# A change to a kernel

A Trainium2 kernel in Tile for eight cores. Each change is traced through the code before it is run; then its result is given, and at the end why.

## The inputs

From the reference program:

~~~python
kernel_name = 'mk_adj_preln_d1_adj_256_335a5b'
_drawn_inputs = setup_float32
def setup_float32(seed: int = 0):
    np.random.seed(seed)
    _w = jnp.asarray
    def _rec_inputs():
        import jax
        import jax.numpy as jnp
        _gk = jax.random.key(0)
        x = -0.000929 + 1 * jax.random.normal(jax.random.fold_in(_gk, 1), (8192, 256), jnp.float32)
        _a = jax.random.bernoulli(jax.random.fold_in(_gk, 2), 0.00390625, (8192, 8192))
        _a = jnp.logical_or(_a, jnp.eye(8192, dtype=bool))
        _af = _a.astype(jnp.float32)
        _af = _af * jax.random.uniform(jax.random.fold_in(_gk, 3), (8192, 8192), jnp.float32, 0.05, 1)
        adj = _af
        return x, adj
    x, adj = _rec_inputs()
    def _L0_gnn_setup():
        import jax, jax.numpy as jnp
        import numpy as np
        N = 4096
        IN = 256
        H = 8
        D = 32
        ALPHA = 0.2
        key = jax.random.key(0)
        ks = jax.random.split(key, 9)
        xav = lambda k, sh: jax.random.normal(k, sh, jnp.float32) * np.float32(np.sqrt(2.0 / (sh[0] + sh[-1])))
        return {'x': jax.random.normal(ks[0], (N, IN), jnp.float32), 'adj_matrix': jax.random.uniform(ks[1], (N, N), jnp.float32), 'W': xav(ks[2], (H * D, IN)), 'We': xav(ks[3], (H, 1)), 'be': jnp.zeros((H,), jnp.float32), 'a_src': xav(ks[4], (H, D)), 'a_dst': xav(ks[5], (H, D)), 'Wr': xav(ks[6], (H * D, IN)), 'br': jnp.zeros((H * D,), jnp.float32)}
    _L0_gnn_all = _L0_gnn_setup()
    _L0_gnn_in = {k: v for k, v in _L0_gnn_all.items() if k in ('W', 'We', 'be', 'a_src', 'a_dst', 'Wr', 'br', )}
    del _L0_gnn_all
    return {
        "x": x,
        "adj": adj,
        "L0_gnn_W": _L0_gnn_in["W"],
        "L0_gnn_We": _L0_gnn_in["We"],
        "L0_gnn_be": _L0_gnn_in["be"],
        "L0_gnn_a_src": _L0_gnn_in["a_src"],
        "L0_gnn_a_dst": _L0_gnn_in["a_dst"],
        "L0_gnn_Wr": _L0_gnn_in["Wr"],
        "L0_gnn_br": _L0_gnn_in["br"],
    }
def setup_float32(seed=0):
    import zlib
    import numpy as np
    out = dict(_drawn_inputs(seed))
    spreads = {'L0_gnn_be': (0.0, 0.8), 'L0_gnn_br': (0.0, 0.1)}
    factors = {'L0_gnn_We': 3.947, 'L0_gnn_a_src': 2.776}
    for name, (base, spread) in spreads.items():
        noise = np.random.default_rng([zlib.crc32(name.encode()), seed]).standard_normal(out[name].shape)
        drawn = base * np.exp(spread * noise) if base else spread * noise
        out[name] = jnp.asarray(drawn.astype(out[name].dtype))
    for name, factor in factors.items():
        out[name] = (out[name] * factor).astype(out[name].dtype)
    return out
def setup_inputs():
    return {k: jnp.asarray(v).astype(jnp.bfloat16) for k, v in setup_float32(0).items()}
~~~

## The kernel

This version passes the check below.

~~~python
import collections
import contextlib
import concourse.bass as bass
from concourse import mybir
BF = mybir.dt.bfloat16
F16 = mybir.dt.float16
F32 = mybir.dt.float32
U32 = mybir.dt.uint32
ACT = mybir.ActivationFunctionType
ALU = mybir.AluOpType
AX = mybir.AxisListType
NCORE = 8
N = 8192
R = N // NCORE
NT = R // 128
F = 256
H = 8
D = 32
FH = F + H
TW = FH
PW = F + 2 * H
NP = 32
GQ = 4
HP = NP // GQ
KR = 36
KL = 40
L = 56
KO = L - KR
CG = KR - KO
NS = NP + KR
NFL = 64 + CG + 2
BIG = 1.0e30
FMIN = 1.17549435e-38
def input_shard_spec():
    return {
        "x": (("core_a", "core_b", "hbm"), None),
        "adj": (("core_a", "core_b", "hbm"), None),
    }
def kernel(tc, ins, outs):
    nc = tc.nc
    x, adj = ins["x"], ins["adj"]
    W, We, be = ins["L0_gnn_W"], ins["L0_gnn_We"], ins["L0_gnn_be"]
    a_src, a_dst = ins["L0_gnn_a_src"], ins["L0_gnn_a_dst"]
    Wr, br = ins["L0_gnn_Wr"], ins["L0_gnn_br"]
    out = outs[0]
    groups = [list(range(NCORE))]
    table = nc.dram_tensor("node_table", [N, TW], BF)
    oall = nc.dram_tensor("out_all", [NT, NCORE, 128, F], BF)
    xrd = nc.dram_tensor("residual", [NT, 128, F], F32)
    lbounce = nc.dram_tensor("lbounce", [NT, 128 * NP], F16)
    adjv = adj[:, :].rearrange("(t p) c -> p t c", p=128)
    outer = contextlib.ExitStack()
    es = contextlib.ExitStack()
    with outer, es:
        cst = outer.enter_context(tc.sbuf_pool(name="cst", bufs=1))
        pad = es.enter_context(tc.sbuf_pool(name="pad", bufs=3))
        pc = es.enter_context(tc.sbuf_pool(name="pc", bufs=2))
        pO = es.enter_context(tc.sbuf_pool(name="pO", bufs=1))
        ET = mybir.EngineType
        with tc.manual_schedule(engines={ET.Pool}):
            ident = cst.tile([128, 128], BF, name="ident")
            nc.gpsimd.memset(ident[:], 0.0)
            nc.gpsimd.affine_select(out=ident[:], in_=ident[:], compare_op=ALU.not_equal, fill=1.0, base=0,
                                    pattern=[[-1, 128]], channel_multiplier=1)
            hmask = cst.tile([128, 2, H], BF, name="hmask")
            nc.gpsimd.memset(hmask[:], 1.0)
            nc.gpsimd.affine_select(out=hmask[:], in_=hmask[:], compare_op=ALU.is_ge, fill=0.0, base=0,
                                    pattern=[[128, 2], [-D, H]], channel_multiplier=1)
            nc.gpsimd.affine_select(out=hmask[:], in_=hmask[:], compare_op=ALU.is_ge, fill=0.0, base=D - 1,
                                    pattern=[[-128, 2], [D, H]], channel_multiplier=-1)
            pks = []
            for hf in range(2):
                pk = cst.tile([128, 4096], U32, name=f"pk{hf}")
                nc.gpsimd.iota(pk[:], pattern=[[1024, 4], [1, 8], [8, 128]], base=hf * 4096, channel_multiplier=0)
                pks.append(pk)
        w_f = cst.tile([128, H], F32, name="w_f")
        id16 = cst.tile([128, 128], F16, name="id16")
        wI = cst.tile([128, H, 128], BF, name="wI")
        w_bf = cst.tile([128, H], BF, name="w_bf")
        nc.scalar.dma_start(out=w_bf[:], in_=We[:, :].rearrange("h o -> o h").to_broadcast([128, H]))
        with tc.manual_schedule(engines={ET.Pool}):
            nc.gpsimd.tensor_copy(w_f[:], w_bf[:])
            nc.gpsimd.tensor_copy(id16[:], ident[:])
            for h in range(H):
                nc.gpsimd.tensor_scalar(wI[:, h, :], ident[:], w_f[:, h:h + 1], None, op0=ALU.mult)
        pcol_i = cst.tile([128, 2], mybir.dt.int32, name="pcol_i")
        nc.gpsimd.iota(pcol_i[:], pattern=[[1, 2]], base=0, channel_multiplier=8)
        pcol = cst.tile([128, 2], F32, name="pcol")
        nc.vector.tensor_copy(pcol[:], pcol_i[:])
        ones1 = cst.tile([1, 128], BF, name="ones1")
        nc.vector.memset(ones1[:], 1.0)
        onec = cst.tile([128, 1], BF, name="onec")
        nc.vector.memset(onec[:], 1.0)
        s_hl = cst.tile([128, NT, 2, H], BF, name="s_hl")
        T = cst.tile([128, NCORE, NT * TW], BF, name="T")
        pD = es.enter_context(tc.sbuf_pool(name="pD", bufs=4))
        early = contextlib.ExitStack()
        pE = early.enter_context(tc.sbuf_pool(name="pE", bufs=8))
        a_early = []
        def load(t, i, pool):
            a_in = pool.tile([128, 2048], BF, name="a_in")
            nc.sync.dma_start(out=a_in[:], in_=adjv[:, t, i * 2048:(i + 1) * 2048])
            return a_in
        lists, gds, jfs, a_next = {}, {}, {}, []
        fl = cst.tile([128, NFL], F32, name="fl")
        nc.gpsimd.memset(fl[:], 0.0)
        def load_piece(t, c):
            a_in = a_next.pop(0) if a_next else pad.tile([128, 1024], BF, name="a_pc")
            nc.sync.dma_start(out=a_in[:], in_=adjv[:, t, c * 1024:(c + 1) * 1024])
            return a_in
        def pack_piece(c, a_in):
            hi = pks[c // 4][:].bitcast(BF).rearrange("p (c two) -> p c two", two=2)[:, :, 1]
            c0 = (c % 4) * 1024
            nc.scalar.activation(hi[:, c0:c0 + 1024], a_in, ACT.Relu)
        def top(s, cands):
            c0 = s % 32 * 128
            nc.vector.max(cands[:, s, :], pks[s // 32][:].bitcast(F32)[:, c0:c0 + 128])
        pend = collections.deque()
        def fill(n):
            for _ in range(min(n, len(pend))):
                pend.popleft()()
        def merge(t, cands):
            sl = pc.tile([128, NP + KL], F32, name="sl", bufs=8)
            res = pc.tile([128, 168], F32, name="res", bufs=1)
            lu = pc.tile([128, NP], U32, name="lu")
            lf = pc.tile([128, NP], F16, name="lf")
            c4 = cands[:].rearrange("p (a b) k -> p a b k", b=2)
            V = nc.vector
            do = pend.append
            do(lambda: V.tensor_tensor(res[:, 0:32], c4[:, :, 0, 0], c4[:, :, 1, 0], op=ALU.min))
            do(lambda: V.tensor_copy(res[:, 32:160].rearrange("p (k s) -> p k s", k=2),
                                     cands[:].rearrange("p s k -> p k s")[:, 1:3, :]))
            do(lambda: V.max(res[:, 160:168], cands[:, :, 3:8]))
            do(lambda: V.tensor_tensor(fl[:, 0:64], fl[:, 0:64], cands[:, :, 7], op=ALU.max))
            do(lambda: V.tensor_tensor(sl[:, 0:NP], c4[:, :, 0, 0], c4[:, :, 1, 0], op=ALU.max))
            def round_max(r):
                return lambda: V.max(sl[:, NP + 8 * r:NP + 8 * r + 8], res[:])
            def round_drop(r):
                return lambda: V.match_replace(res[:], sl[:, NP + 8 * r:NP + 8 * r + 8], res[:], 0.0)
            extra = [
                lambda: V.tensor_scalar(lu[:], sl[:, 0:NP].bitcast(U32), 0x3F9, None, op0=ALU.bitwise_and),
                lambda: V.tensor_copy(lf[:], lu[:]),
                lambda: nc.scalar.dma_start(out=lbounce[t, :].rearrange("(g p s) -> p g s", g=GQ, p=128),
                                            in_=lf[:].rearrange("p (g s) -> p g s", g=GQ)),
            ]
            do(lambda: V.tensor_tensor(fl[:, NFL - 1:NFL], fl[:, NFL - 1:NFL], res[:, 167:168], op=ALU.max))
            for r in range(KL // 8):
                do(round_max(r))
                if r < KL // 8 - 1:
                    if extra:
                        do(extra.pop(0))
                    do(round_drop(r))
            pend.extend(extra)
            if t % 2:
                do(lambda: V.tensor_copy(res[:, 0:KR], sl[:, NP:NS][:, ::-1]))
            do(lambda: V.tensor_tensor(fl[:, 64:65], fl[:, 64:65], sl[:, NP + KR:NP + KR + 1], op=ALU.max))
            if t % 2:
                do(lambda: V.tensor_copy(sl[:, NP:NS], res[:, 0:KR]))
            av = sl[:].bitcast(BF).rearrange("p (k two) -> p k two", two=2)[:, 0:NS, 1]
            lists[t] = (sl, av)
        def gather_rows(idx, n, name, bufs):
            gs = []
            for k0 in range(0, n, n // 2):
                g = pD.tile([128, n // 2, TW], BF, name=name, bufs=bufs)
                for k in range(n // 2):
                    nc.gpsimd.indirect_dma_start(
                        out=g[:, k, :], out_offset=None, in_=table[:, :],
                        in_offset=bass.IndirectOffsetOnAxis(ap=idx[:, k0 + k:k0 + k + 1], axis=0))
                gs.append(g)
            return gs
        def gather_own(idx):
            return gather_rows(idx, KO, "GO", 7)
        def gather_first(sl, av):
            ji = pc.tile([128, KR], U32, name="ji", bufs=8)
            nc.vector.tensor_scalar(ji[:], sl[:, NP:NS].bitcast(U32), 0x1FFF, None, op0=ALU.bitwise_and)
            jf = pc.tile([128, CG], F32, name="jf", bufs=4)
            nc.vector.scalar_tensor_tensor(jf[:], av[:, NP + KO:NS], 0.0, ji[:, KO:KR], op0=ALU.is_gt, op1=ALU.mult)
            return gather_own(ji), jf
        def gather_rest(slB, avB, avA, jfA):
            ji = pc.tile([128, KR], U32, name="ji", bufs=8)
            nc.vector.tensor_scalar(ji[:], slB[:, NP:NS].bitcast(U32), 0x1FFF, None, op0=ALU.bitwise_and)
            jf = pc.tile([128, CG], F32, name="jf", bufs=4)
            nc.vector.scalar_tensor_tensor(jf[:], avB[:, NP:NP + CG], 0.0, ji[:, 0:CG], op0=ALU.is_gt, op1=ALU.mult)
            nc.vector.tensor_tensor(jf[:], jf[:], jfA[:], op=ALU.add)
            idx = pc.tile([128, CG], U32, name="idx", bufs=4)
            nc.vector.tensor_scalar(idx[:], jf[:], float(N - 1), None, op0=ALU.min)
            ov = pc.tile([128, CG], F32, name="ov", bufs=1)
            nc.vector.scalar_tensor_tensor(ov[:], avA[:, NP + KO:NS], 0.0, avB[:, NP:NP + CG], op0=ALU.is_gt, op1=ALU.mult)
            nc.vector.tensor_tensor(fl[:, 65:65 + CG], fl[:, 65:65 + CG], ov[:], op=ALU.max)
            return [gather_rows(idx, CG, "GS", 4), gather_own(ji[:, CG:KR])]
        def finish_prep(t, cands):
            merge(t, cands)
            def gathers():
                u = t // 2
                if t % 2 == 0:
                    g0, jfs[u] = gather_first(*lists[t])
                    gds[u] = [g0]
                else:
                    gds[u] += gather_rest(*lists[t], lists[t - 1][1], jfs[u])
            pend.append(gathers)
        def new_cands():
            return pc.tile([128, 64, 8], F32, name="cands", bufs=1)
        ms = es.enter_context(tc.manual_schedule(engines={ET.DVE, ET.Activation, ET.PE}))
        with tc.sbuf_pool(name="pa", bufs=1) as pa, tc.sbuf_pool(name="pa2", bufs=3) as pa2, \
                tc.psum_pool(name="ppa", bufs=2) as ppa:
            tb = pa.tile([128, NT, TW], BF, name="tb")
            xs = pa.tile([128, NT, F], BF, name="xs")
            xv = x[:, :].rearrange("(t p) f -> p t f", p=128)
            nc.sync.dma_start(out=xs[:, 0:4, :], in_=xv[:, 0:4, :])
            nc.sync.dma_start(out=xs[:, 4:8, :], in_=xv[:, 4:8, :])
            af = pa.tile([128, 2, 2], BF, name="af")
            nc.scalar.dma_start(out=af[:, 0, :], in_=a_dst[:, :].rearrange("(c q) d -> (q d) c", c=2))
            nc.scalar.dma_start(out=af[:, 1, :], in_=a_src[:, :].rearrange("(c q) d -> (q d) c", c=2))
            w_nat = pa.tile([128, 2, F], BF, name="w_nat")
            nc.sync.dma_start(out=w_nat[:], in_=W[:, :].rearrange("(c p) k -> p c k", p=128))
            brow = pa.tile([1, PW + F], BF, name="brow")
            nc.vector.memset(brow[:], 0.0)
            nc.scalar.dma_start(out=brow[:, FH:PW], in_=be[:].unsqueeze(0))
            nc.scalar.dma_start(out=brow[:, PW:PW + F], in_=br[:].unsqueeze(0))
            wr_nat = pa.tile([128, 2, F], BF, name="wr_nat")
            nc.scalar.dma_start(out=wr_nat[:], in_=Wr[:, :].rearrange("(c p) k -> p c k", p=128))
            a_early = [load(i // 4, i % 4, pE) for i in range(8)]
            mv = pa.tile([128, NT, 2], F32, name="mv")
            sd = pa.tile([128, NT], F32, name="sd")
            rs = pa.tile([128, NT], F32, name="rs")
            nb = pa.tile([128, NT], F32, name="nb")
            def stats(ts):
                sts = [pa2.tile([128, 6], F32, name="st", bufs=4) for _ in ts]
                for t, st in zip(ts, sts):
                    nc.vector.bn_stats(st[:], xs[:, t, :])
                for t, st in zip(ts, sts):
                    nc.vector.bn_aggr(mv[:, t, :], st[:])
            def deviation(qs):
                nc.vector.tensor_scalar(sd[:, qs], mv[:, qs, 1], 1e-5, None, op0=ALU.add)
                nc.scalar.activation(sd[:, qs], sd[:, qs], ACT.Sqrt)
            def scales(qs):
                nc.vector.reciprocal(rs[:, qs], sd[:, qs])
                nc.vector.scalar_tensor_tensor(nb[:, qs], mv[:, qs, 0], -1.0, rs[:, qs], op0=ALU.mult, op1=ALU.mult)
            wT = pa.tile([128, 2, PW + F], BF, name="wT")
            def weights(src, off):
                for kc in range(2):
                    pt = ppa.tile([128, 2, 128], BF, name="pt")
                    for oc in range(2):
                        nc.tensor.transpose(pt[:, oc, :], src[:, oc, kc * 128:(kc + 1) * 128], ident[:])
                    nc.vector.tensor_copy(wT[:, kc, off:off + F], pt[:].rearrange("p c k -> p (c k)"))
                    if off == 0:
                        pw = ppa.tile([128, 2 * H], F32, name="psc")
                        for oc in range(2):
                            nc.tensor.matmul(pw[:], w_nat[:, oc, kc * 128:(kc + 1) * 128],
                                             ablk[:, oc, :, :].rearrange("p j h -> p (j h)"),
                                             start=oc == 0, stop=oc == 1)
                        nc.vector.tensor_copy(wT[:, kc, F:F + 2 * H], pw[:])
            yT = pa.tile([128, NT, 2, 128], BF, name="yT")
            tabv = table[:, :].rearrange("(r p t) c -> r p t c", r=NCORE, p=128)
            HT = NT // 2
            incs, pts, phs = [], {}, {}
            pieces = collections.deque((t, c) for t in range(2) for c in range(8))
            early_cands = new_cands()
            segs = collections.deque(range(64))
            def early_pack():
                if pieces:
                    t, c = pieces.popleft()
                    pack_piece(c, a_early[4 * t + c // 2][:, c % 2 * 1024:c % 2 * 1024 + 1024])
            def early_top(n):
                for _ in range(min(n, len(segs))):
                    top(segs.popleft(), early_cands)
            def scaled_rows(t):
                y = pa2.tile([128, F], BF, name="y")
                nc.vector.tensor_scalar(y[:], xs[:, t, :], rs[:, t:t + 1], nb[:, t:t + 1], op0=ALU.mult, op1=ALU.add)
                pts[t] = ppa.tile([128, 2, 128], BF, name="pt")
                for kc in range(2):
                    nc.tensor.transpose(pts[t][:, kc, :], y[:, kc * 128:(kc + 1) * 128], ident[:])
            def project(t):
                nc.vector.tensor_scalar(yT[:, t, :, :], pts.pop(t)[:], 0.0, None, op0=ALU.max)
                ph = ppa.tile([128, F], F32, name="ph")
                psc = ppa.tile([128, 2 * H], F32, name="psc")
                phs[t] = ph, psc
                for kc in range(2):
                    nc.tensor.matmul(ph[:], yT[:, t, kc, :], wT[:, kc, 0:F], start=kc == 0, stop=kc == 1)
                for kc in range(2):
                    nc.tensor.matmul(psc[:], yT[:, t, kc, :], wT[:, kc, F:PW], start=kc == 0, stop=False)
                nc.tensor.matmul(psc[:], ones1[:], brow[:, F:PW], start=False, stop=True)
            def rows_out(t):
                ph, psc = phs.pop(t)
                nc.scalar.copy(tb[:, t, 0:F], ph[:])
                nc.vector.tensor_scalar(tb[:, t, F:FH].bitcast(F16), psc[:, 0:H], -6.0e4, 6.0e4, op0=ALU.max, op1=ALU.min)
                nc.vector.tensor_copy(s_hl[:, t, 0, :], psc[:, H:2 * H])
                early_top(1)
                nc.vector.tensor_tensor(s_hl[:, t, 1, :], psc[:, H:2 * H], s_hl[:, t, 0, :], op=ALU.subtract)
                if t % HT == HT - 1:
                    incs.append(cc.remote_dma_broadcast_einops(
                        tabv[:, :, t + 1 - HT:t + 1, :].rearrange("r p t c -> r p (t c)"),
                        tb[:, t + 1 - HT:t + 1, :].rearrange("p t c -> p (t c)"),
                        remote_sem=rv, repeat="R p f -> S R p f"))
            lo, hi = slice(0, 4), slice(4, 8)
            stats(range(4))
            deviation(lo)
            stats(range(4, 8))
            deviation(hi)
            ablk = pa.tile([128, 2, 2, H], BF, name="ablk")
            for j in range(2):
                nc.vector.tensor_tensor(ablk[:, :, j, :], hmask[:], af[:, j, :].unsqueeze(2).to_broadcast([128, 2, H]),
                                        op=ALU.mult)
            weights(w_nat, 0)
            scales(lo)
            scales(hi)
            scaled_rows(0)
            scaled_rows(1)
            early_pack()
            with tc.collective(replica_groups=groups, shared_outs=[table[:, :]], sems=1) as cc:
                (rv,) = cc.sems
                for t in range(NT):
                    project(t)
                    if t + 2 < NT:
                        scaled_rows(t + 2)
                    early_top(1)
                    if t > 0:
                        rows_out(t - 1)
                    early_top(1)
                    early_pack()
                rows_out(NT - 1)
                cc.wait_inc(rv, sum(incs), acquire=[table[:, :]])
            early_top(2)
            weights(wr_nat, PW)
            xq = pa.tile([128, NT, F], F32, name="xq")
            a_next += [pad.tile([128, 1024], BF, name="a_pc") for _ in range(3)]
            for t in range(NT):
                pr = ppa.tile([128, F], F32, name="ph")
                for kc in range(2):
                    nc.tensor.matmul(pr[:], yT[:, t, kc, :], wT[:, kc, PW:PW + F], start=kc == 0, stop=False)
                nc.tensor.matmul(pr[:], ident[:], xs[:, t, :], start=False, stop=False)
                nc.tensor.matmul(pr[:], ones1[:], brow[:, PW:PW + F], start=False, stop=True)
                nc.scalar.copy(xq[:, t, :], pr[:])
            nc.scalar.dma_start(out=xrd[:, :, :].rearrange("t p f -> p t f"), in_=xq[:])
            for a_in in a_next:
                nc.scalar.copy(a_in[:, 0:1], xq[:, NT - 1, 0:1])
        early_top(64)
        finish_prep(0, early_cands)
        for _ in range(4):
            early_pack()
        fill(5)
        early_cands = new_cands()
        segs += range(64)
        while pend:
            fill(1)
            early_top(1)
            if len(segs) % 8 == 0:
                early_pack()
        while segs:
            early_top(1)
            if len(segs) % 8 == 0:
                early_pack()
        finish_prep(1, early_cands)
        fill(5)
        early.close()
        SPLIT = ((0, NP), (NP, NS))
        def empty_slots(t):
            mk = pc.tile([128, NS], BF, name="mk")
            nc.vector.tensor_scalar(mk[:], lists[t][1], 0.0, -BIG, op0=ALU.is_le, op1=ALU.mult)
            return mk
        def score0(t, b, mk):
            av = lists[t][1]
            k0, k1 = SPLIT[b]
            n = k1 - k0
            zp = psZ.tile([128, n, H], F32, name=f"zp{b}")
            nc.tensor.matmul(zp[:], ident[:], mk[:, k0:k1].unsqueeze(2).to_broadcast([128, n, H]), start=True, stop=False)
            for q in range(2):
                nc.tensor.matmul(zp[:], ident[:], s_hl[:, t, q, :].unsqueeze(1).to_broadcast([128, n, H]),
                                 start=False, stop=False)
            for h in range(H):
                nc.tensor.matmul(zp[:, :, h], wI[:, h, :], av[:, k0:k1], start=False, stop=False)
            return zp
        def add_target(zp, run):
            g, n, z0 = run
            b = int(z0 >= NP)
            k = z0 - SPLIT[b][0]
            nc.tensor.matmul(zp[:, k:k + n, :], id16[:], g[:, 0:n, F:FH].bitcast(F16), start=False,
                             stop=z0 + n == SPLIT[b][1])
        def onehot_masks(t, hf):
            n = 128 * NP // 2
            bc = pB.tile([128, n], F16, name="bc")
            nc.sync.dma_start(out=bc[:], in_=lbounce[t, hf * n:(hf + 1) * n].unsqueeze(0).to_broadcast([128, n]))
            oh = pB.tile([128, 2, n], BF, name="oh")
            for b in range(2):
                nc.vector.tensor_scalar(oh[:, b, :], bc[:], pcol[:, b:b + 1], None, op0=ALU.is_equal)
            return oh
        FIRST_PK = (NT - 2) * GQ + 1
        def onehot_rows(t, oh, g):
            p = t * GQ + g
            if p < FIRST_PK:
                G = pG.tile([128, HP, TW], BF, name="G")[:]
            elif p < FIRST_PK + 6:
                v = pks[(p - FIRST_PK) // 3][:].bitcast(BF)
                k0 = (p - FIRST_PK) % 3 * HP * TW
                G = v[:, k0:k0 + HP * TW].rearrange("p (s c) -> p s c", c=TW)
            else:
                G = pG.tile([128, HP, TW], BF, name="G")[:]
            ohv = oh[:].rearrange("p b (g e s) -> p b g e s", g=GQ // 2, s=HP)
            for s2 in range(HP // 2):
                pg = psG.tile([128, 2, 512], F32, name="pg")
                for q in range(2):
                    s = 2 * s2 + q
                    for b in range(2):
                        blk = 2 * (g * HP + s) + b
                        nc.tensor.matmul(pg[:, q, 0:TW], ohv[:, b, g % (GQ // 2), :, s],
                                         T[:, blk // NT, (blk % NT) * TW:(blk % NT + 1) * TW],
                                         start=b == 0, stop=b == 1)
                nc.scalar.copy(G[:, 2 * s2:2 * s2 + 2, :], pg[:, :, 0:TW])
            return G
        def new_z():
            return pc.tile([128, NS, H], F32, name="z", bufs=1)
        def leaky(z, zp, b):
            k0, k1 = SPLIT[b]
            nc.vector.tensor_tensor(z[:, k0:k1, :], z[:, k0:k1, :], zp[:], op=ALU.max)
        def scaled(z, zp, b):
            k0, k1 = SPLIT[b]
            nc.scalar.activation(z[:, k0:k1, :], zp[:], ACT.Copy, scale=0.2)
        def exps(z, P2, k0, k1, nm, l2):
            nc.vector.tensor_reduce(nm, z[:, k0:k1, :].rearrange("p k h -> p h k"), axis=AX.X, op=ALU.max, negate=True)
            for h in range(H):
                nc.scalar.activation(P2[:, k0:k1, h, :], z[:, k0:k1, h].unsqueeze(2).to_broadcast([128, k1 - k0, 2]),
                                     ACT.Exp, bias=nm[:, h:h + 1], accum_out=l2[:, h:h + 1])
        def new_weights():
            P2 = pc.tile([128, NS, H, 2], BF, name="P2")
            nm = pc.tile([128, 2, H], F32, name="nm", bufs=3)
            l2 = pc.tile([128, 2, H], F32, name="l2", bufs=3)
            return P2, nm, l2
        def weigh(P2, acc, run, shared, first=0, end=NS, later=False):
            g, n, z0 = run
            p2 = P2[:, z0:z0 + n, :, :]
            if shared is None:
                dst = g
            else:
                dst = shared
            v = lambda ap: ap[:, 0:n, 0:F].rearrange("p k (h d two) -> p k h d two", h=H, two=2)
            nc.vector.tensor_tensor(v(dst[:]), v(g[:]), p2.unsqueeze(3).to_broadcast([128, n, H, D // 2, 2]), op=ALU.mult)
            def add():
                for k in range(n):
                    nc.tensor.matmul(acc, ident[:], dst[:, k, 0:F], start=z0 + k == first, stop=z0 + k == end - 1)
            if later:
                return add
            add()
        def joint(nm, l2):
            nM = pc.tile([128, H], F32, name="nM", bufs=1)
            cw = pc.tile([128, 2, H], F32, name="cw")
            lc = pc.tile([128, 2, H], F32, name="lc", bufs=1)
            ls = pc.tile([128, H], F32, name="ls", bufs=1)
            two = lambda v: v[:].unsqueeze(1).to_broadcast([128, 2, H])
            return [
                lambda: nc.vector.tensor_tensor(nM[:], nm[:, 0, :], nm[:, 1, :], op=ALU.min),
                lambda: nc.vector.tensor_tensor(cw[:], two(nM), nm[:], op=ALU.subtract),
                lambda: nc.scalar.activation(cw[:], cw[:], ACT.Exp),
                lambda: nc.vector.tensor_tensor(lc[:], l2[:], cw[:], op=ALU.mult),
                lambda: nc.vector.tensor_tensor(ls[:], lc[:, 0, :], lc[:, 1, :], op=ALU.add),
                lambda: nc.vector.reciprocal(ls[:], ls[:]),
                lambda: nc.vector.tensor_tensor(cw[:], cw[:], two(ls), op=ALU.mult),
            ], cw
        def by_head(dst, acc, w):
            nc.vector.scalar_tensor_tensor(dst.rearrange("p (h d) -> p h d", h=H),
                                           acc.rearrange("p (h d) -> p h d", h=H), 2.0,
                                           w.unsqueeze(2).to_broadcast([128, H, D]), op0=ALU.mult, op1=ALU.mult)
        def normalize(t, accs, xr, l2, cw=None):
            o1 = pO.tile([128, F], F32, name="o1")
            if cw is None:
                rl = pc.tile([128, H], F32, name="rl")
                nc.vector.reciprocal(rl[:], l2[:, 0, :])
                by_head(o1[:], accs[0], rl[:])
            else:
                by_head(o1[:], accs[0], cw[:, 0, :])
                nc.vector.tensor_tensor(xr[:], xr[:], o1[:], op=ALU.add)
                by_head(o1[:], accs[1], cw[:, 1, :])
            ot = pO.tile([128, F], BF, name="ot", bufs=2)
            nc.vector.tensor_tensor(ot[:], o1[:], xr[:], op=ALU.add)
            with tc.collective(replica_groups=groups, shared_outs=[oall[t, :, :, :]], sems=1) as cc:
                (rv,) = cc.sems
                inc = cc.remote_dma_broadcast_einops(oall[t, :, :, :], ot[:], remote_sem=rv, repeat="R p f -> S R p f")
                cc.wait_inc(rv, inc, acquire=[oall[t, :, :, :]])
        def store(t, queue=nc.sync):
            queue.dma_start(out=out[:, :].rearrange("(r t p) f -> t r p f", r=NCORE, p=128)[t, :, :, :],
                              in_=oall[t, :, :, :])
        pG = es.enter_context(tc.sbuf_pool(name="pG", bufs=9))
        pB = es.enter_context(tc.sbuf_pool(name="pB", bufs=2))
        psG = es.enter_context(tc.psum_pool(name="psG", bufs=2))
        psA = es.enter_context(tc.psum_pool(name="psA", bufs=2))
        psZ = es.enter_context(tc.psum_pool(name="psZ", bufs=1))
        def first_rows(t):
            ohs = [onehot_masks(t, 0), onehot_masks(t, 1)]
            return [onehot_rows(t, ohs[g * 2 // GQ], g) for g in range(GQ)]
        def load_T(r):
            nc.sync.dma_start(out=T[:, r, :], in_=table[r * R:(r + 1) * R, :].rearrange("(p t) c -> p (t c)", p=128))
        todo = [(t, i) for t in range(2, NT) for i in range(4)]
        loads = collections.deque()
        state = {"load": 0, "pack": 0, "top": 0}
        def next_load():
            k = state["load"]
            if k < 2 * len(todo):
                loads.append(load_piece(todo[k // 2][0], k % 8))
                state["load"] += 1
        def next_pack():
            k = state["pack"]
            if k < 2 * len(todo):
                pack_piece(k % 8, loads.popleft()[:])
                state["pack"] += 1
                next_load()
        def next_top():
            k = state["top"]
            if k < len(todo):
                t, i = todo[k]
                if i == 0:
                    fill(5)
                    state["cands"] = new_cands()
                for q in range(16):
                    top(16 * i + q, state["cands"])
                    fill(1)
                state["top"] += 1
                next_pack()
                next_pack()
                if i == 3:
                    finish_prep(t, state["cands"])
        for _ in range(3):
            next_load()
        for i in range(6):
            next_pack()
            load_T(i)
        load_T(6)
        load_T(7)
        for i in range(4):
            next_top()
        fill(len(pend))
        mk = empty_slots(0)
        zps = [score0(0, b, mk) for b in range(2)]
        G = {0: first_rows(0)}
        row_queue = collections.deque((t, g) for t in range(1, NT) for g in range(GQ))
        halves = {}
        def produce(n):
            ps = [row_queue.popleft() for _ in range(n)]
            for t, g in ps:
                if g % (GQ // 2) == 0:
                    halves[t, g * 2 // GQ] = onehot_masks(t, g * 2 // GQ)
            for t, g in ps:
                G.setdefault(t, []).append(onehot_rows(t, halves[t, g * 2 // GQ], g))
        for i in range(4):
            next_top()
        fill(len(pend))
        own = ((KO // 2, KO // 2, CG // 2, CG // 2), (CG // 2, CG // 2, KO // 2, KO // 2))
        def slots(t):
            far = gds[t // 2][t % 2] + gds[t // 2][t % 2 + 1]
            return [(g, HP, HP * i) for i, g in enumerate(G[t])] + [(g, n, NP + z0) for g, n, z0 in zip(far, own[t % 2], (0, own[t % 2][0], 2 * own[t % 2][0], KR - own[t % 2][3]))]
        runs = slots(0)
        for run in runs:
            add_target(zps[int(run[2] >= NP)], run)
        z = new_z()
        for b in range(2):
            scaled(z, zps[b], b)
            leaky(z, zps[b], b)
        wts = new_weights()
        exps(z, wts[0], 0, NS, wts[1][:, 0, :], wts[2][:, 0, :])
        mk = empty_slots(1)
        zps = [score0(1, b, mk) for b in range(2)]
        prev = None
        quota = [4, 4, 4, 3, 1, 0, 0, 0]
        def open_tile(t):
            xr = pO.tile([128, F], F32, name="xr", bufs=2)
            nc.sync.dma_start(out=xr[:], in_=xrd[t, :, :])
            if t > 1:
                store(t - 2)
            return xr, psA.tile([128, 2, F], F32, name="acc")
        for t in range(NT - 3):
            xr, acc = open_tile(t)
            apart = [runs[i - GQ][0] if t % 2 == 0 and i >= GQ + 2 else None for i in range(len(runs))]
            P2 = wts[0]
            w = lambda i: weigh(P2, acc[:, 0, :], runs[i], apart[i])
            tops = quota[t]
            most = 2
            if t == NT - 4:
                most = 3
                while tops > 0:
                    next_top()
                    tops -= 1
            produce(3)
            if tops > 0:
                next_top()
            fill(most)
            w(0)
            produce(1)
            nruns = slots(t + 1)
            fill(most)
            w(1)
            fill(most)
            if prev is not None:
                normalize(*prev)
            if tops > 1:
                next_top()
            fill(most)
            w(2)
            for run in nruns[:GQ]:
                add_target(zps[0], run)
            fill(most)
            w(3)
            fill(most)
            nz = new_z()
            scaled(nz, zps[0], 0)
            for run in nruns[GQ:]:
                add_target(zps[1], run)
            scaled(nz, zps[1], 1)
            if tops > 2:
                next_top()
            fill(most)
            if tops > 3:
                next_top()
            fill(most)
            w(4)
            fill(most)
            if t < 2:
                produce(1)
            w(5)
            leaky(nz, zps[0], 0)
            fill(most - 1)
            leaky(nz, zps[1], 1)
            fill(most - 1)
            prev = (t, [acc[:, 0, :]], xr, wts[2])
            wts = new_weights()
            exps(nz, wts[0], 0, NS, wts[1][:, 0, :], wts[2][:, 0, :])
            fill(most)
            w(6)
            fill(most)
            w(7)
            runs = nruns
            fill(len(pend))
            if t == 4:
                marks = mark(tc, fl, groups, cst)
            mk = empty_slots(t + 2)
            zps = [score0(t + 2, b, mk) for b in range(2)]
        def far_scores(nz, zp, w, parts):
            for run in parts:
                add_target(zp, run)
            scaled(nz, zp, 1)
            leaky(nz, zp, 1)
            exps(nz, w[0], NP, NS, w[1][:, 1, :], w[2][:, 1, :])
        tA, tB, tC = NT - 3, NT - 2, NT - 1
        xr, acc = open_tile(tA)
        P2 = wts[0]
        w = lambda i, later=False: weigh(P2, acc[:, 0, :], runs[i], None, later=later)
        produce(1)
        w(0)
        produce(1)
        w(1)
        produce(1)
        normalize(*prev)
        w(2)
        nruns = slots(tB)
        for run in nruns[:GQ]:
            add_target(zps[0], run)
        nz = new_z()
        scaled(nz, zps[0], 0)
        produce(1)
        w(3)
        w(4)
        w(5)
        adds = [w(6, True), w(7, True)]
        for run in nruns[GQ:]:
            add_target(zps[1], run)
        scaled(nz, zps[1], 1)
        adds.pop(0)()
        adds.pop(0)()
        for b in range(2):
            leaky(nz, zps[b], b)
        prev = (tA, [acc[:, 0, :]], xr, wts[2])
        wts = new_weights()
        exps(nz, wts[0], 0, NS, wts[1][:, 0, :], wts[2][:, 0, :])
        mk = empty_slots(tC)
        zps = [score0(tC, b, mk) for b in range(2)]
        xr, acc = open_tile(tB)
        runs, P2 = nruns, wts[0]
        w = lambda i, later=False: weigh(P2, acc[:, 0, :], runs[i], runs[i - GQ][0] if i >= GQ + 2 else None, later=later)
        produce(1)
        w(0)
        produce(1)
        nruns = slots(tC)
        w(1)
        for run in nruns[:GQ]:
            add_target(zps[0], run)
        normalize(*prev)
        w(2)
        nz = new_z()
        scaled(nz, zps[0], 0)
        w(3)
        w(4)
        wtsB, wts = wts, new_weights()
        leaky(nz, zps[0], 0)
        exps(nz, wts[0], 0, NP, wts[1][:, 0, :], wts[2][:, 0, :])
        w(5)
        w(6)
        w(7)
        prev = (tB, [acc[:, 0, :]], xr, wtsB[2])
        for run in nruns[GQ:]:
            add_target(zps[1], run)
        scaled(nz, zps[1], 1)
        leaky(nz, zps[1], 1)
        exps(nz, wts[0], NP, NS, wts[1][:, 1, :], wts[2][:, 1, :])
        runs = nruns
        xr, acc = open_tile(tC)
        P2, nm, l2 = wts
        last = psG.tile([128, 2, 512], F32, name="pg")
        accs = [acc[:, 0, :], last[:, 0, 0:F]]
        for i in range(GQ):
            weigh(P2, accs[0], runs[i], None, 0, NP)
            if i == 1:
                normalize(*prev)
        steps, cw = joint(nm, l2)
        for i in range(GQ, 8):
            weigh(P2, accs[1], runs[i], None, NP, NS)
            for _ in range(3):
                if steps:
                    steps.pop(0)()
            if i == 6:
                store(NT - 2, nc.scalar)
            if i == 5:
                pf = mark_matmul(tc, marks, onec, psG)
        normalize(tC, accs, xr, l2, cw)
        total = mark_sum(tc, pf, cst)
        store(NT - 1, nc.scalar)
        es.close()
        over = nc.values_load(total[0:1, 0:1], min_val=0, max_val=1 << 20)
        with tc.If(over > 0):
            with tc.sbuf_pool(name="again", bufs=1) as again, tc.psum_pool(name="agp", bufs=1) as agp:
                full = recount(tc, adj, fl, again)
                total2 = mark_sum(tc, mark_matmul(tc, mark(tc, full, groups, again), onec, agp), again)
                over2 = nc.values_load(total2[0:1, 0:1], min_val=0, max_val=1 << 20)
            with tc.If(over2 > 0):
                dense(tc, adj, out, T, ident, id16, wI, s_hl, xrd, groups)
def mark(tc, fl, groups, pool):
    nc = tc.nc
    fm = pool.tile([128, 1], F32, name="fm")
    nc.vector.tensor_reduce(fm[:], fl[:], axis=AX.X, op=ALU.max)
    fb = pool.tile([128, 2], BF, name="fb")
    nc.vector.tensor_scalar(fb[:], fm[:].to_broadcast([128, 2]), FMIN, None, op0=ALU.is_ge)
    fa = pool.tile([128, NCORE, 2], BF, name="fa")
    with tc.collective(replica_groups=groups, shared_outs=[fa[:]], sems=1) as cc:
        (rv,) = cc.sems
        inc = cc.remote_dma_broadcast_einops(fa[:], fb[:], remote_sem=rv, repeat="R p f -> S p R f")
        cc.wait_inc(rv, inc, acquire=[fa[:]])
    return fa
def mark_matmul(tc, fa, onec, psum):
    pf = psum.tile([128, 2, 512], F32, name="pg")
    tc.nc.tensor.matmul(pf[0:1, 0, 0:NCORE], onec[:], fa[:, :, 0], start=True, stop=True)
    return pf
def mark_sum(tc, pf, pool):
    nc = tc.nc
    fs = pool.tile([1, 1], F32, name="fs")
    nc.vector.tensor_reduce(fs[:], pf[0:1, 0, 0:NCORE], axis=AX.X, op=ALU.add)
    fi = pool.tile([1, 1], mybir.dt.int32, name="fi")
    nc.vector.tensor_copy(fi[:], fs[:])
    return fi
def recount(tc, adj, fl, pool):
    nc = tc.nc
    fx = pool.tile([128, NFL], F32, name="fx")
    nc.vector.tensor_copy(fx[:, 64:NFL], fl[:, 64:NFL])
    nc.vector.memset(fx[:, 0:64], 0.0)
    with tc.For_i(0, NT, 1) as i:
        a = pool.tile([128, 64, 128], BF, name="a")
        nc.sync.dma_start(out=a[:].rearrange("p s c -> p (s c)"), in_=adj[bass.ds(i * 128, 128), :])
        nc.vector.tensor_scalar(a[:], a[:], 0.0, None, op0=ALU.is_gt)
        n = pool.tile([128, 64], F32, name="n")
        nc.vector.tensor_reduce(n[:], a[:], axis=AX.X, op=ALU.add)
        nc.vector.scalar_tensor_tensor(fx[:, 0:64], n[:], 8.5, fx[:, 0:64], op0=ALU.is_gt, op1=ALU.max)
    return fx
def dense(tc, adj, out, T, ident, id16, wI, s_hl, xrd, groups):
    nc = tc.nc
    sd = nc.dram_tensor("source_scores", [NT, 128, 2 * H], BF)
    rows = nc.dram_tensor("rows", [NT, 128, F], BF)
    rall = nc.dram_tensor("rows_all", [NCORE, 128, NT * F], BF)
    nc.sync.dma_start(out=sd[:, :, :].rearrange("t p c -> p t c"), in_=s_hl[:].rearrange("p t q h -> p t (q h)"))
    with tc.sbuf_pool(name="big", bufs=1) as big, tc.sbuf_pool(name="sm", bufs=2) as sm:
        with tc.psum_pool(name="dz", bufs=2) as dz, tc.psum_pool(name="dt", bufs=2) as dt, \
                tc.psum_pool(name="da", bufs=2) as da:
            with tc.For_i(0, NT, 1) as i:
                a = big.tile([128, N], BF, name="a")
                nc.sync.dma_start(out=a[:], in_=adj[bass.ds(i * 128, 128), :])
                st = sm.tile([128, 2, H], BF, name="st")
                nc.sync.dma_start(out=st[:], in_=sd[bass.ds(i, 1), :, :].rearrange("o p (q h) -> (o p) q h", q=2))
                xr = sm.tile([128, F], F32, name="xr")
                nc.sync.dma_start(out=xr[:], in_=xrd[bass.ds(i, 1), :, :].rearrange("o p f -> (o p) f"))
                mk = big.tile([128, N], BF, name="mk")
                nc.vector.tensor_scalar(mk[:], a[:], 0.0, -BIG, op0=ALU.is_le, op1=ALU.mult)
                ot = sm.tile([128, F], BF, name="ot")
                for h in range(H):
                    z = big.tile([128, N], F32, name="z")
                    for c in range(N // 512):
                        cs = slice(c * 512, c * 512 + 512)
                        zp = dz.tile([128, 512], F32, name="zp")
                        nc.tensor.matmul(zp[:], ident[:], mk[:, cs], start=True, stop=False)
                        nc.tensor.matmul(zp[:], wI[:, h, :], a[:, cs], start=False, stop=False)
                        for q in range(2):
                            nc.tensor.matmul(zp[:], ident[:], st[:, q, h:h + 1].to_broadcast([128, 512]),
                                             start=False, stop=False)
                        for b in range(4):
                            blk = 4 * c + b
                            k = (blk % NT) * TW + F + h
                            nc.tensor.matmul(zp[:, b * 128:b * 128 + 128],
                                             T[:, blk // NT, k:k + 1].bitcast(F16).to_broadcast([128, 128]), id16[:],
                                             start=False, stop=b == 3)
                        nc.scalar.activation(z[:, cs], zp[:], ACT.Copy, scale=0.2)
                        nc.vector.tensor_tensor(z[:, cs], z[:, cs], zp[:], op=ALU.max)
                    nm = sm.tile([128, 1], F32, name="nm")
                    nc.vector.tensor_reduce(nm[:], z[:], axis=AX.X, op=ALU.max, negate=True)
                    l = sm.tile([128, 1], F32, name="l")
                    P = big.tile([128, N], BF, name="P")
                    nc.scalar.activation(P[:], z[:], ACT.Exp, bias=nm[:], accum_out=l[:])
                    acc = da.tile([128, D], F32, name="acc")
                    for c in range(N // 512):
                        pt = dt.tile([128, 4, 128], BF, name="pt")
                        for b in range(4):
                            nc.tensor.transpose(pt[:, b, :], P[:, (4 * c + b) * 128:(4 * c + b + 1) * 128], ident[:])
                        PT = sm.tile([128, 4, 128], BF, name="PT")
                        nc.scalar.copy(PT[:], pt[:])
                        for b in range(4):
                            blk = 4 * c + b
                            k = (blk % NT) * TW + h * D
                            nc.tensor.matmul(acc[:], PT[:, b, :], T[:, blk // NT, k:k + D],
                                             start=blk == 0, stop=blk == N // 128 - 1)
                    rl = sm.tile([128, 1], F32, name="rl")
                    nc.vector.reciprocal(rl[:], l[:])
                    nc.vector.scalar_tensor_tensor(ot[:, h * D:h * D + D], acc[:], rl[:], xr[:, h * D:h * D + D],
                                                   op0=ALU.mult, op1=ALU.add)
                nc.sync.dma_start(out=rows[bass.ds(i, 1), :, :].rearrange("o p f -> (o p) f"), in_=ot[:])
        every = big.tile([128, NT, F], BF, name="every")
        nc.sync.dma_start(out=every[:], in_=rows[:, :, :].rearrange("t p f -> p t f"))
        with tc.collective(replica_groups=groups, shared_outs=[rall[:, :, :]], sems=1) as cc:
            (rv,) = cc.sems
            inc = cc.remote_dma_broadcast_einops(rall[:, :, :], every[:].rearrange("p t f -> p (t f)"), remote_sem=rv,
                                                 repeat="R p f -> S R p f")
            cc.wait_inc(rv, inc, acquire=[rall[:, :, :]])
        for r in range(NCORE):
            nc.sync.dma_start(out=out[r * R:(r + 1) * R, :].rearrange("(t p) f -> p t f", p=128),
                              in_=rall[r, :, :].rearrange("p (t f) -> p t f", t=NT))
~~~

## The check

Each version is built for the chip and then run in the instruction-level simulator with its race detector on. The run must end, and the outputs must be finite and agree with the reference within bounds. A version can fail by a data race, a semaphore race, a deadlock, NaN or inf, wrong values, a read of memory that it has not written, or a refusal by the build. The simulator fills memory that was never written with NaN and refuses most reads of bytes that still belong to an earlier tile. Tile gives a tile its slot at its first write; tiles of one tag take their slots in the order in which the code first writes them, while other ready work may be reordered; a deadlock over slots is found when the kernel is built.

## Change 1, to the kernel above

~~~diff
--- before.py
+++ after.py
@@ -572,12 +572,12 @@
             w = lambda i: weigh(P2, acc[:, 0, :], runs[i], apart[i])
             tops = quota[t]
             most = 2
+            produce(3)
             if t == NT - 4:
                 most = 3
                 while tops > 0:
                     next_top()
                     tops -= 1
-            produce(3)
             if tops > 0:
                 next_top()
             fill(most)
@@ -611,7 +611,7 @@
             fill(most)
             w(4)
             fill(most)
-            if t < 2:
+            if t < NT - 4:
                 produce(1)
             w(5)
             leaky(nz, zps[0], 0)
@@ -641,39 +641,35 @@
         xr, acc = open_tile(tA)
         P2 = wts[0]
         w = lambda i, later=False: weigh(P2, acc[:, 0, :], runs[i], None, later=later)
-        produce(1)
-        w(0)
-        produce(1)
-        w(1)
-        produce(1)
-        normalize(*prev)
-        w(2)
         nruns = slots(tB)
         for run in nruns[:GQ]:
             add_target(zps[0], run)
+        w(0)
+        w(1)
+        produce(2)
+        normalize(*prev)
         nz = new_z()
         scaled(nz, zps[0], 0)
-        produce(1)
+        w(2)
         w(3)
-        w(4)
-        w(5)
-        adds = [w(6, True), w(7, True)]
         for run in nruns[GQ:]:
             add_target(zps[1], run)
         scaled(nz, zps[1], 1)
-        adds.pop(0)()
-        adds.pop(0)()
+        w(4)
+        w(5)
         for b in range(2):
             leaky(nz, zps[b], b)
-        prev = (tA, [acc[:, 0, :]], xr, wts[2])
-        wts = new_weights()
+        wtsA, wts = wts, new_weights()
         exps(nz, wts[0], 0, NS, wts[1][:, 0, :], wts[2][:, 0, :])
+        produce(1)
+        w(6)
+        w(7)
+        prev = (tA, [acc[:, 0, :]], xr, wtsA[2])
         mk = empty_slots(tC)
         zps = [score0(tC, b, mk) for b in range(2)]
         xr, acc = open_tile(tB)
         runs, P2 = nruns, wts[0]
         w = lambda i, later=False: weigh(P2, acc[:, 0, :], runs[i], runs[i - GQ][0] if i >= GQ + 2 else None, later=later)
-        produce(1)
         w(0)
         produce(1)
         nruns = slots(tC)
@@ -690,12 +686,12 @@
         leaky(nz, zps[0], 0)
         exps(nz, wts[0], 0, NP, wts[1][:, 0, :], wts[2][:, 0, :])
         w(5)
+        for run in nruns[GQ:]:
+            add_target(zps[1], run)
+        scaled(nz, zps[1], 1)
         w(6)
         w(7)
         prev = (tB, [acc[:, 0, :]], xr, wtsB[2])
-        for run in nruns[GQ:]:
-            add_target(zps[1], run)
-        scaled(nz, zps[1], 1)
         leaky(nz, zps[1], 1)
         exps(nz, wts[0], NP, NS, wts[1][:, 1, :], wts[2][:, 1, :])
         runs = nruns
~~~

### Trace

1. The diff in order.
 - Main loop head: `produce(3)` moves above the `if t == NT - 4` block, so at t=4 it precedes the last `next_top()`. Touches tags `G`, `bc`, `oh`, `pg`, and the `pks` buffers.
 - Main loop middle: `if t < 2` becomes `if t < NT - 4`, i.e. t < 4. Two more `produce(1)` calls, at t=2 and t=3. Tag `G`.
 - Tile tA: three early `produce(1)` calls go, `slots(tB)` and the first `add_target` runs move to the front, one `produce(2)` and one later `produce(1)` remain. The `adds` deferral goes. Scores and `exps` for tB come before `w(6)`, `w(7)`; `wtsA` is kept for `prev`. Tags `P2`, `nm`, `l2`, `z`, `zp0`, `zp1`.
 - Tile tB: the leading `produce(1)` goes.
 - Tile tB, later: `add_target` and `scaled` of the far part move ahead of `w(6)`, `w(7)`.

2. Total of produced rows. `row_queue` holds 7 × 4 = 28 entries, p = 4 to 31. Before the change: 5 × 4 + 2 = 22 in the loop, 4 in tA, 2 in tB, 28 in all. After it: 5 × 4 + 4 = 24, then 2 + 1 in tA, then 1 in tB, again 28. `popleft` never meets an empty queue.

3. Is G complete when `slots` reads it? Before iteration t there are 5t rows, and 5t + 4 by `nruns = slots(t + 1)`, which needs 4(t + 1). At t=0 this is 4 against 4, at t=2 14 against 12, at t=4 24 against 20. `slots(tB)` needs 24 rows and has 24. `slots(tC)` needs 28 and has 24 + 2 + 1 + 1 = 28. The lists are complete each time.

4. Does the moved `produce(3)` overwrite live `pks` data at t=4? Twenty rows precede it, so it makes p = 24, 25, 26. FIRST_PK = 6 × 4 + 1 = 25, so p=25 and 26 go to `pks[(p - FIRST_PK) // 3]` = `pks[0]`. The tops done before t=4 are 4 + 4 + 4 + 4 + 4 + 3 = 23, so the remaining one is (7, 3), whose segments are 48 to 63, and `top` reads `pks[s // 32]` = `pks[1]`. Packs number 6 + 2k, which reaches 48 at k=21, so `next_pack()` writes nothing more. The readers of `pks[0]`, (7, 0) and (7, 1), are issued at t=3, and Tile tracks the write after them. Then p=28, the first in `pks[1]`, is made in tA, after every top. These bytes are free.

5. Is there room in the tag `G`? `pG` is opened with `bufs=9`, and `onehot_rows` takes a `G` tile for every p below 25 and for p=31. A tile is held until its last access: the multiply in place in `weigh` and the TensorE matmuls `nc.tensor.matmul(acc, ident[:], dst[:, k, 0:F], ...)`. For even t, `runs[2]` and `runs[3]` are also the destinations of `w(6)` and `w(7)`, so they are held until the end of the iteration.

6. Counting held tiles in program order.
 - t=0: `first_rows(0)` leaves 4. `produce(3)` gives 7, `w(0)` 6, `produce(1)` 7, `w(1)` 6, the conditional `produce(1)` 7, and `w(6)`, `w(7)` give 5.
 - t=1 (odd, `apart` all None): 5, then 8, `w(0)` 7, `produce(1)` 8, `w(1)` to `w(3)` 5, conditional `produce(1)` 6.
 - t=2: 6, then 9, `w(0)` 8, `produce(1)` 9, `w(1)` 8. The newly enabled `produce(1)` gives 9, which still fits. `w(6)`, `w(7)` give 7.
 - t=3: 7 held, p = 12 to 18. `produce(3)` makes p = 19, 20, 21, which needs 10 slots. All three are below 25, so none is in `pks`.

 With the old condition t=3 began with 6 and peaked at 9, which agrees with the constant 9.

7. Can a slot come free before p=21 is written? At t=3 the seven held tiles are G[3] (p = 12 to 15) and the first three of G[4] (p = 16 to 18). The earliest release is p=12, in `w(0)`, and the code has `produce(3)`, `next_top()`, `fill(most)`, then `w(0)`. The pending `fill` actions belong to `merge` and the gathers and do not touch `G`. DVE, Activation and PE are under `tc.manual_schedule`, so the code's order holds there: the scheduler is not free to lift `w(0)`.

8. Following the wait. The first write of p=21 is `nc.scalar.copy(G[:, 2 * s2:2 * s2 + 2, :], pg[:, :, 0:TW])` on ScalarE, which needs a slot. PE may fill two `pg` tiles (`psG` has `bufs=2`); the third of p=21's four waits for that copy to release the first. PE therefore stays in p=21's matmuls and never reaches the `acc` matmuls of `w(0)`, which alone end the use of p=12. Copy waits for slot, slot for the `w(0)` matmuls, and these stand behind PE work that waits for the copy. The cycle is closed by fixed engine orders.

9. Remaining places. Masks: at t=3 the three rows are (4,3), (5,0), (5,1), one older half plus one new, within `pB`'s two. In tA, `P2` has two buffers and `wtsA` plus `wts` are both; the `P2` of t=4 was finished before. `z` has one buffer, and its former reader, `exps` in t=4, precedes `new_z()`. `zp0` and `zp1` for tB are written by `score0` at the end of t=4, before the advanced `add_target` runs.

10. The tB reorder. `add_target(zps[1], ...)` reads the F:FH columns of nruns' far gathers. For tB and tC these include shared `GS` tiles, but `w(6)` and `w(7)` write to `runs[2]` and `runs[3]`, so the gathers stay intact. The order of the `acc` matmuls is unchanged, and PE takes the two groups in distinct PSUM tiles. Nothing fails here.

11. Weighing. The one fault is slot demand on tag `G`: ten tiles against nine at t=3, produced by the extra `produce(1)` at t=2. It is certain, because it depends on program order and not on timing, and it precedes any execution, since the scheduler finds a deadlock over slots at build time. The forecast is a deadlock.

Verdict before the run: it deadlocks (chance of passing: 4 in 100).

### Result

The version deadlocked.

~~~text
concourse.bass_interp.DeadlockException: Deadlock detected!
Tile GO_2853 (needed by I-2856, InstDMACopy from kernel.py::166) is waiting for a slot of tag 'GO' (without tag= or offset=, a tile's tag is its name) of pool 'pD' (bufs=7); all of that tag's slots are held by GO_1381, GO_1412, GO_1854, GO_1885, GO_2365, GO_2396, GO_2822.
Tile G_2969 (needed by I-2975, InstTensorCopy from kernel.py::408) is waiting for a slot of tag 'G' (without tag= or offset=, a tile's tag is its name) of pool 'pG' (bufs=9); all of that tag's slots are held by G_2062, G_2218, G_2467, G_2492, G_2517, G_2574, G_2735, G_2919, G_2944.
Tile pg_2982 (needed by I-2983, InstMatmult from kernel.py::405) is waiting for a slot of tag 'pg' (without tag= or offset=, a tile's tag is its name) of pool 'psG' (bufs=2); all of that tag's slots are held by pg_2970, pg_2976.
Tile xr_3657 (needed by I-3658, InstDMACopy from kernel.py::564) is waiting for a slot of tag 'xr' (without tag= or offset=, a tile's tag is its name) of pool 'pO' (bufs=2); all of that tag's slots are held by xr_2910, xr_3237.
If the tiles on a line above must be live at the same time, raise bufs= for their tag or give some of them another tag.
Core 0, ins I-2981, InstTensorCopy from kernel.py::408 deadlocked waiting for instruction I-2975, InstTensorCopy from kernel.py::408 to start in instruction I-2981
Core 0, ins I-2984, InstMatmult from kernel.py::405 deadlocked waiting for instruction I-2983, InstMatmult from kernel.py::405 to start in instruction I-2984
Core 0, ins I-2985, InstMatmult from kernel.py::405 deadlocked waiting for instruction I-2984, InstMatmult from kernel.py::405 to start in instruction I-2985
Core 0, ins I-2987, InstTensorCopy from kernel.py::408 deadlocked waiting for instruction I-2984, InstMatmult from kernel.py::405 to complete in instruction I-2987
[cut]
~~~

## Trying a fix

Steps 6 to 8 found it: `G_2969` is p=21, and `G_2062` to `G_2944` are p=12 to 20, filling `bufs=9`; `pg_2982` is its third `pg`. The `GO` and `xr` waits follow. The row made at t=2 must move to t=4, where p=25 onward needs no `pG` slot.

~~~diff
--- before.py
+++ after.py
@@ -612,5 +612,5 @@
             w(4)
             fill(most)
-            if t < NT - 4:
+            if t != 2:
                 produce(1)
             w(5)
~~~

Rows before t=3 fall to 18, so six tiles are held and `produce(3)` reaches nine. The t=3 row leaves seven for t=4, where p=23 and 24 make nine and p=25, 26, 27 go to `pks[0]`, whose last `top` ran at t=3. All 28 rows remain, with 28 before `slots(tB)`. Masks stay within two. The remaining risk is a fault hidden in the reordered tA and tB; recounting `P2`, `z`, `GO` and `GS` shows none. Chance of passing: 88 in 100.

The patched version passed the check.

The run confirms the cause and that tA and tB hold no second fault that the check finds; the patched version was not run on a chip. The patch cures the fault for the check and gives up only the extra row at t=2. "must move to t=4" is too strong: by the same count, `bufs=10` for `pG` would also meet the demand of this tag, if SBUF has room; that was not run. "p=25 onward needs no `pG` slot" holds to p=30; p=31 takes one. "All 28 rows remain, with 28 before `slots(tB)`" mixes two counts: the first 28 are the entries of `row_queue`, of which 24 are taken before `slots(tB)`; the second 28 are these 24 and the four rows of `first_rows(0)`.

## Why change 1 failed

The rule, from the waits on slots and the manual engine order: a `G` tile needs one of nine slots before its first write, so when all nine are held, the work that frees one must not stand behind that write, or behind work that waits for it, on an in-order engine.

The earlier passing kernel was protected by `if t < 2:`, which left six `G` tiles held when t=3 began, so its `produce(3)` just fitted.

On a chip. The build stops while the instructions are being ordered, so no program exists and nothing reaches a chip.

The trace in hindsight. Steps 6 to 8 decided it, and the message bears them out.

The counts of steps 2 to 4 (28 rows, 23 tops before t=4) hold on recount. The build stopped before the result could test the tA and tB reorders of steps 9 and 10; the patched version keeps them and passes, which settles them for the simulator only.

To carry over. When a change moves tile production earlier in a manually scheduled loop, count the tiles of that tag held at each first write against `bufs`, carrying the count across iterations. Where the count exceeds `bufs`, check whether the release sits behind that write, or behind work that waits for it, on an in-order engine; here the write is on ScalarE and the release on PE.
